# A change to a kernel

A Trainium2 kernel in raw Bass. Each change is traced through the code before it is run; then its result is given, and at the end why.

## The inputs

From the reference program:

~~~python
kernel_name = 'mk_recurrent_d2_jaxref_r8_56ee85'
~~~

The reference program's inputs, by name, type and shape:

~~~text
L0_attn_x: float32 [4, 1024, 128]
L0_attn_Wq: float32 [128, 128]
L0_attn_Wk: float32 [128, 128]
L0_attn_Wv: float32 [128, 128]
L0_attn_Wproj: float32 [128, 128]
L0_attn_lq1: float32 [8]
L0_attn_lk1: float32 [8]
L0_attn_lq2: float32 [8]
L0_attn_lk2: float32 [8]
L0_ffn_w_gate: float32 [352, 128]
L0_ffn_w_up: float32 [352, 128]
L0_ffn_w_down: float32 [128, 352]
L1_attn_Wq: float32 [128, 128]
L1_attn_Wk: float32 [128, 128]
L1_attn_Wv: float32 [128, 128]
L1_attn_Wo: float32 [128, 128]
L1_attn_norm_const: float32 [1, 16, 1, 1]
L1_ffn_wg: float32 [8, 128]
L1_ffn_w1: float32 [8, 256, 128]
L1_ffn_w3: float32 [8, 256, 128]
L1_ffn_w2: float32 [8, 128, 256]
~~~

## The kernel

This version passes the check below. Parts that the changes do not touch are left out, as marked.

~~~python
import math
from contextlib import ExitStack, contextmanager
import numpy as np
import concourse.bass as bass
from concourse import mybir
F32 = mybir.dt.float32
F16 = mybir.dt.float16
U32 = mybir.dt.uint32
ALU = mybir.AluOpType
ACT = mybir.ActivationFunctionType
AX = mybir.AxisListType
ds = bass.ds
P = 128
BATCH, T, C = 4, 1024, 128
TILES = BATCH * T // P
GT = 4
GROUPS = TILES // GT
GN = GT * P
HEADS0 = 8
SUB = 2 * HEADS0
HD = 8
QUADS = 4
PAIRS = QUADS // 2
RB = P // QUADS
KB = T // P
QC = 512
NQC = T // QC
INNER = 352
BLK = 16
ICH = [(0, 128), (128, 128), (256, 96)]
HEADS1 = 16
EXPERTS, EI = 8, 256
TB = T // P
FIRST, EARLIER = BATCH - 1, BATCH - 2
# ... lines 35 to 41 stand in the diff
HELD = ((EARLIER * 2 * T - EXPERTS * (P - 1) + P - 1) // P) // BODY
WHOLE = ((FIRST * 2 * T - EXPERTS * (P - 1) + P - 1) // P) // TRIO
PARTS = 4
PARTS_OF = PARTS * EXPERTS
LISTS = (0, HELD * BODY, BODIES * BODY)
LIST = LISTS[2] - LISTS[1]
SOON = 5
BLANK = 11
SPARE = BODY * P
ROUND_MAGIC = 1.5 * 2.0 ** 23
LAMBDA_INIT = 0.8 - 0.6 * math.exp(-0.3 * 4)
RMS_EPS = float(np.finfo(np.float32).eps)
LN_EPS = 1e-5
FP4_SLOPE = 2.0 ** 22 / 6.0
FP4_BASE = 2.0 ** 22 * 4.0 / 3.0
FP4_SHRINK = 1.0 - 2.0 ** -22
class Memory:
    pass
def bcast(ap, axis, n):
    wide = ap.unsqueeze(axis)
    shape = list(wide.shape)
    shape[axis] = n
    return wide.broadcast_to(shape)
def once(eng, sem, count):
    if not (isinstance(count, int) and count <= 0):
        eng.wait_ge(sem, count)
@contextmanager
def phase(nc, label, carried=()):
    sems = list(carried)
    with ExitStack() as ctx:
        def sb(name, cols, dt=F32):
            return ctx.enter_context(nc.sbuf_tensor(f"{label}_{name}", [P, cols], dt))[:, :]
        def bank(name, banks=1, dt=F32):
            return ctx.enter_context(nc.psum_tensor(f"{label}_{name}", [P, banks * (512 if dt == F32 else 1024)], dt))[:, :]
        def sem(name):
            sems.append(nc.alloc_semaphore(name=f"{label}_{name}"))
            return sems[-1]
        yield sb, bank, sem
        nc.clear_and_free_semaphores(sems)
        nc.all_engine_barrier()
def load_x(eng, io, m, b, start=0, end=KB):
    src = io["L0_attn_x"].rearrange("b (t p) c -> b p t c", p=P)[b]
    dst = m.x[:, b * T:(b + 1) * T].rearrange("p (t c) -> p t c", c=C)
    return eng.dma_start(dst[:, start:end], src[:, start:end])
def project_phase(nc, io, m):
    with phase(nc, "project") as (sb, bank, sem), ExitStack() as ctx:
        HQK = 2 * SUB
        stats, moments = sb("stats", GT * 6), sb("moments", GT * 2)
        sdev, rstd, pad, warm = sb("sdev", GT), sb("rstd", GT), sb("pad", 1), sb("root_loaded", 1)
        xn = [sb(f"xn{i}", GN) for i in range(2)]
        xn_t = [sb(f"xn_t{i}", GN) for i in range(2)]
        sq = sb("qk_square", GT * HQK * HD)
        ssum, sroot, rrms = sb("qk_sum", GT * HQK), sb("qk_root", GT * HQK), sb("qk_rrms", GT * HQK)
        qcos, qsin = sb("qk_cos", GT * HQK * HD), sb("qk_sin", GT * HQK * HD)
        rot, unit = ([sb(f"{what}_{n}", GT * SUB * HD) for n in "qk"] for what in ("rotated", "unit"))
        parts = [[sb(f"parts_{n}{i}", GT * SUB * RB, F16) for n in "qk"] for i in range(2)]
        ps_xt = bank("ps_xt")
        ps_qkv = bank("ps_qkv", 4)
        ps_turn = [bank(f"ps_turn{i}", 1, F16) for i in range(2)]
        FP4 = 6 * P + INNER
        fp4_power, fp4_ratio = sb("fp4_power", FP4), sb("fp4_ratio", FP4)
        fp4_amax, fp4_scale, fp4_inverse = (sb(f"fp4_{n}", FP4 // BLK) for n in ("amax", "scale", "inverse"))
        ps_w = bank("ps_w")
        fp4_step = [sem(f"fp4_step{i}") for i in range(8)]
        w_turned, w_kept = sem("w_turned"), [sem(f"w_kept{j}") for j in range(3)]
        x_in, fp4_in = [sem(f"x_in{b}") for b in range(1, BATCH)], sem("fp4_in")
        x_first, att_in, rope_in, small_in = [sem(f"x_first{i}") for i in range(2)], sem("att_in"), sem("rope_in"), sem("small_in")
# ... lines 109 to 112 left out
        for gu in range(2):
            jobs.append([(fp4_ratio[0:r, (3 * gu + i) * P:(3 * gu + i + 1) * P], r, P) for i, (_, r) in enumerate(ICH)])
# ... lines 115 to 126 left out
        rotated, unit_made = ([sem(f"{what}_{n}") for n in "qk"] for what in ("rotated", "unit_made"))
# ... lines 128 to 131 left out
        qk_psum = qkv4[:, :, 0:2 * C].rearrange("p t (h d) -> p t h d", d=HD)
# ... lines 133 to 139 left out
        def run(eng, body, after=lambda u: None):
# ... lines 141 to 151 left out
        def qk_home(group, q):
            g, odd = group
            dst = m.qk[:, ds((g - odd) * (QUADS * T) + q * 2 * T, 2 * T)].rearrange("p (w n) -> p w n", w=2)
            return dst[:, :, odd * GN:(odd + 1) * GN], ps_turn[q % 2].rearrange("p (w n) -> p w n", w=2)
        LAST_GROUP = (GROUPS - 1, (GROUPS - 1) % 2)
        def first_products(group):
            return group is not None and isinstance(group[0], int) and group[0] == 0
        block = ctx.enter_context(nc.Block())
        @block.vector
        def _(dve):
# ... lines 162 to 185 left out
            def statistics(group):
                g, odd = group
                once(dve, normed, g)
                if isinstance(g, int) and g < 2:
                    dve.wait_ge(x_first[g], 16)
                if isinstance(g, int) and g == 2:
                    for seq in range(1, BATCH):
                        dve.wait_ge(x_in[seq - 1], 16)
                for j in range(GT):
                    ins = nc.vector.bn_stats(stats[:, 6 * j:6 * j + 6], m.x[:, ds(g * GN + j * P, P)])
# ... lines 196 to 201 left out
            def normalise(group):
# ... lines 203 to 208 left out
                for j in range(GT):
                    ins = nc.vector.tensor_scalar(xn[odd][:, j * P:(j + 1) * P], m.x[:, ds(g * GN + j * P, P)],
# ... lines 211 to 218 left out
            def turn_half(group, h):
                g, odd = group
                tiles = slice(h * GT // 2, (h + 1) * GT // 2)
                if h == 0 and isinstance(g, int) and g == 0:
# ... lines 223 to 265 left out
            def after(u):
# ... lines 267 to 276 left out
                if u == GROUPS:
# ... lines 278 to 282 left out
                    for i, (_, r) in enumerate(ICH):
# ... lines 284 to 293 left out
        def _(sp):
# ... lines 295 to 306 left out
            with sp.Fori(0, GROUPS // 2) as it:
                for half in range(2):
                    sp.wait_ge(normed, 2 * it + half + 1)
                    sp.dma_start(m.xn[:, ds((2 * it + half) * GN, GN)], xn[half]).then_inc(xn_saved[half], 16)
# ... lines 311 to 314 left out
        def _(pool):
# ... lines 316 to 335 left out
            nc.gpsimd.affine_select(out=m.ident, in_=m.ident, compare_op=ALU.not_equal, fill=1.0, base=0,
                                    pattern=[[-1, P]], channel_multiplier=1).then_inc(ident_made, 1)
            heads = m.block_mask.rearrange("p (h d) -> p h d", d=HD)
            nc.gpsimd.affine_select(out=heads, in_=heads, compare_op=ALU.is_ge, fill=0.0, base=0,
                                    pattern=[[-HD, HEADS1], [0, HD]], channel_multiplier=1).then_inc(const_made, 1)
            pool.wait_ge(const_made, 3)
            nc.gpsimd.affine_select(out=heads, in_=heads, compare_op=ALU.is_ge, fill=0.0, base=HD - 1,
                                    pattern=[[HD, HEADS1], [0, HD]], channel_multiplier=-1)
            run(pool, body)
        @block.scalar
        def _(act):
# ... lines 347 to 350 left out
            def square(group, h):
# ... lines 352 to 354 left out
                nc.scalar.activation(sq.rearrange("p (t c) -> p t c", t=GT)[:, tiles], qkv4[:, tiles, 0:2 * C],
                                     ACT.Square).then_inc(squared, 1)
                dst = m.v[:, ds((g - odd) * (T // 2), T)].rearrange("p (w t d) -> p t w d", w=PAIRS, d=C // PAIRS)
                nc.scalar.activation(dst[:, odd * GT + h * GT // 2:odd * GT + (h + 1) * GT // 2],
                                     qkv4[:, tiles, 2 * C:3 * C].rearrange("p t (w d) -> p t w d", d=C // PAIRS),
# ... lines 360 to 425 left out
        def _(pe):
            def stay_awake(n):
                for _ in range(n):
# ... lines 429 to 441 left out
            def body(a, b, c, d):
                if b:
                    g, odd = b
                    if isinstance(g, int) and g == 0:
                        pe.wait_ge(v_centred, 1)
                    pe.wait_ge(xt_kept, g + 1)
                    for h in range(2):
                        once(pe, half_turned[h], g)
                        once(pe, v_kept[h], g)
                        for j in range(h * GT // 2, (h + 1) * GT // 2):
                            ins = nc.tensor.matmul(qkv4[:, j, 0:3 * C], xn_t[odd][:, j * P:(j + 1) * P],
                                                   m.att_w[:, 0:3 * C], start=True, stop=True)
                        ins.then_inc(qkv_made[h], 1)
                if d:
                    g, odd = d
                    if isinstance(g, int) and g == 0:
# ... lines 458 to 480 left out
            def turn_weights(j):
                at = 0
                for src, rows, cols in jobs[j]:
                    ins = nc.tensor.transpose(ps_of[j][0:cols, at:at + rows], src, m.ident[0:rows, 0:rows])
                    at += rows
# ... lines 486 to 488 left out
            for _ in range(4):
# ... lines 490 to 536 left out
def attention_phase(nc, io, m):
    with phase(nc, "attend") as (sb, bank, sem), ExitStack() as ctx:
# ... lines 539 to 562 left out
        zeros = sb("zeros", ROW)
        ring = [bank(f"ring{i}", 2) for i in range(3)]
# ... lines 565 to 570 left out
        s_made, exp_made = ([[sem(f"{n}{k}_{p}") for p in range(2)] for k in range(NU)] for n in ("s_made", "exp_made"))
# ... lines 572 to 612 left out
        def _(sp):
# ... lines 614 to 617 left out
            def clear(a):
                sp.dma_start(blank[ds(a, 1)].rearrange("a p r c -> (a p) r c"), bcast(zeros, 1, BLANK)).then_inc(slots_blank, 16)
            sp.wait_ge(zero_made, 1)
            with sp.Fori(1, ITER - 1) as it:
                for slot in range(2):
                    sp.wait_ge(s_made[NU - 1][1], 2 * it + slot + 1)
                    sp.dma_start(qk_slot[slot], m.qk[:, ds((2 * it + slot + 2) * 2 * T, 2 * T)]).then_inc(qk_staged[slot], 16)
# ... lines 625 to 630 left out
        def _(pool):
            def stage_v(it, slot):
                src = m.v[:, ds(it * AO, AO)].rearrange("p (j h d) -> p j h d", h=QUADS, d=2 * HD)
# ... lines 634 to 639 left out
            def mask(it, k):
                slot, u = divmod(k, NU)
                for pair in range(2):
                    pool.wait_ge(exp_made[u][pair], 2 * it + slot + 1)
                    pool.sem_inc(mask_go, 1)
                    for _, _, at, _ in UNITS[u][1]:
                        edge = probs(k, pair)[:, :, at:at + P]
                        ins = nc.gpsimd.affine_select(out=edge, in_=edge, compare_op=ALU.is_ge, fill=0.0, base=0,
                                                      pattern=[[0, 2], [1, P]], channel_multiplier=-1)
                    ins.then_inc(masked[u], 1)
            def square_heads(it):
                once(pool, head_var_made, it)
                pool.wait_ge(o_joined[NQC - 1], it + 1)
                ao = m.ao[:, ds(it * AO, AO)]
# ... lines 654 to 686 left out
        def _(act):
# ... lines 688 to 703 left out
            def place(it, n):
# ... lines 705 to 710 left out
                if (i := at_tile(n, DOWN + 1, 0)) is not None:
                    act.wait_ge(down_made, 4 * it + i + 1)
                    nc.scalar.activation(ty, ps_f[:, 0:P], ACT.Tanh, scale=0.25).then_inc(ty_made, 1)
                    if isinstance(it, int) and it == ITER - 1 and i >= GT - 2:
# ... lines 715 to 717 left out
        def _(dve):
            def divide_o(it, slot, qc):
# ... lines 720 to 725 left out
                if slot == 1:
                    dve.wait_ge(o_divided[qc], 2 * it + 2)
                    both = m.ao[:, ds(it * AO + qc * NOB * 2 * HD, NOB * 2 * HD)].rearrange("p (c d) -> p c d", d=2 * HD)
                    nc.vector.tensor_tensor(both, dst, o_scaled[qc].rearrange("p (c d) -> p c d", d=2 * HD),
                                            ALU.add).then_inc(o_joined[qc], 1)
            def round_x(it, part):
                ins = fp4_part(nc, dve, part, m.xn[:, ds(it * GN, GN)], x_buf, xq, 1e-12, xq_step, it + 2)
# ... lines 733 to 748 left out
            def place(it, n):
# ... lines 750 to 755 left out
                if isinstance(it, int) and it == 0:
# ... lines 757 to 780 left out
                if (i := at_tile(n, DOWN + 1, 2)) is not None:
                    dve.wait_ge(ty_made, 4 * it + i + 1)
                    nc.vector.scalar_tensor_tensor(out=m.g0[:, ds(it * GN + i * P, P)], in0=ty, scalar=1.0, in1=ps_f[:, 0:P],
# ... lines 784 to 786 left out
                for part, (step, tick) in enumerate(((6, 3), (7, 0), (8, 0), (11, 3), (12, 0), (16, 3), (18, 0))):
                    if n == 4 * step + tick and not (isinstance(it, int) and it == ITER - 1):
# ... lines 789 to 791 left out
                if isinstance(it, int) and it == ITER - 1 and n == FIRST_REC:
                    dve.wait_ge(first_dev_made, 1)
                    nc.vector.reciprocal(first_rec, first_dev).then_inc(first_rec_made, 1)
                if n == LATE:
                    if isinstance(it, int) and it == ITER - 1:
# ... lines 797 to 799 left out
                    nc.vector.tensor_reduce(m.head_var[:, ds(it * NH, NH)], head_sq.rearrange("p (n d) -> p n d", d=2 * HD),
# ... lines 801 to 808 left out
        def _(pe):
            def wait_free(it, *use):
# ... lines 811 to 814 left out
                if user[0] == "x":
                    if not (isinstance(it, int) and it == 0):
# ... lines 817 to 833 left out
            def stay_awake(n):
                for _ in range(n):
                    nc.tensor.matmul(ps_o[:, 0:P], m.ident, m.ident, start=True, stop=True)
            def scores(it, k, pair):
                slot, u = divmod(k, NU)
                qc, segs = UNITS[u]
                first = isinstance(it, int) and it == 0
# ... lines 841 to 845 left out
                for j, off, at, cols in segs:
                    for s in range(2):
                        rows = slice(RB * (2 * pair + s), RB * (2 * pair + s + 1))
                        ins = nc.tensor.matmul(dst[:, s * QC + at:s * QC + at + cols], qk[rows, T + j * P:T + (j + 1) * P],
                                               qk[rows, qc * QC + off:(qc + 1) * QC], start=True, stop=True)
# ... lines 851 to 871 left out
            def gate(it, i):
                first = isinstance(it, int) and it == 0
# ... lines 874 to 880 left out
            def turn_hidden(it, i):
                if isinstance(it, int) and it == 0 and i == 0:
# ... lines 883 to 894 left out
            def place(it, n):
                k, tick = divmod(n, 4)
                first = isinstance(it, int) and it == 0
# ... lines 898 to 921 left out
            for _ in range(14):
# ... lines 923 to 927 left out
def load_tile(sp, m, s, t):
    return copy_tile(sp, m, s, sp.value_load(m.tile_place[0:1, ds(t, 1)], min_val=0, max_val=PLACES - 1))
def copy_tile(sp, m, s, place):
    src = m.slots.rearrange("(n p) c -> n p c", p=P)[ds(place, 1)].rearrange("a p c -> (a p) c")
    return sp.dma_start(m.x_pairs[s // TRIO][:, s % TRIO * ROW:(s % TRIO + 1) * ROW], src)
def scatter_rows(pool, m, rows, scattered):
    for t, c in rows:
        u, j = divmod(t, TB)
        pool.indirect_dma_start(m.slots, bass.IndirectOffsetOnAxis(m.slot_index[u][c][:, j:j + 1], 0),
                                m.rows[c][:, t * ROW:(t + 1) * ROW], None).then_inc(scattered, 16)
def linear_stage(nc, io, m, sb, bank, sem):
# ... lines 939 to 947 left out
    qk_sq = sb("qk_square", HT * 2 * C)
    qk = sb("qk1", TB * 2 * C)
# ... lines 950 to 954 left out
    order, logit, rest = (sb(n, LG) for n in ("expert_order", "logits", "logits_rest"))
# ... lines 956 to 958 left out
    before, earlier = sb("tokens_before", P), sb("parts_before", PARTS_OF * PARTS_OF)
    before16, ones16 = sb("tokens_before16", P, F16), sb("ones16", P, F16)
    tile_no, tile_nof = sb("tile_number_int", LIST, U32), sb("tile_number", LIST)
    own_no, own_nof = sb("own_number_int", 2, U32), sb("own_number", 2)
    tile_sel, tile_exp = sb("tile_select", 2 * PARTS_OF), sb("tile_expert", BODIES * BODY)
# ... lines 964 to 968 left out
    base = sb("part_base", PARTS_OF + 1)
    lead = [sb("lead", EXPERTS * EXPERTS), xt]
    tile_off = sb("tile_offset", LIST)
    digit, word, carry = sb("digit", BODIES * BODY), sb("body_word", BODIES), sb("carried_word", BODIES)
    after = sb("next_expert", BODIES, U32)
# ... lines 974 to 983 left out
    row_marked = sem("row_marked")
# ... lines 985 to 990 left out
    lists_made, counted, tile_offs = sem("lists_made"), sem("counted"), sem("tile_offs")
# ... lines 992 to 1003 left out
    qk_tile = qk.rearrange("p (t c) -> p t c", c=2 * C)
    batch = lambda x, u: x[:, u * T:(u + 1) * T]
    row = lambda c, t: m.rows[c][:, t * ROW:(t + 1) * ROW]
    token = lambda t: m.rows[0][:, t * ROW:t * ROW + C]
    lead_of = lambda c: m.rows[c].rearrange("p (t c) -> p t c", c=ROW)[:, :, C + 1]
# ... lines 1009 to 1013 left out
    def sync(sp):
# ... lines 1015 to 1017 left out
        rows = [m.rows[c].rearrange("p (t c) -> p t c", c=ROW) for c in range(2)]
        for u in range(BATCH):
# ... lines 1020 to 1023 left out
            sp.dma_start(rows[1][:, u * TB:(u + 1) * TB, 0:C],
                         rows[0][:, u * TB:(u + 1) * TB, 0:C]).then_inc(row_copied, 16)
    def vector(dve):
# ... lines 1027 to 1107 left out
        def norm_qk(u, part):
# ... lines 1109 to 1115 left out
            nc.vector.scalar_tensor_tensor(out=dst, in0=bcast(nrec.rearrange("p (t h) -> p t h", t=HT), 3, HD), scalar=1e12,
                                           in1=bank_pair(part)[:, :, 0:2 * C].rearrange("p t (h d) -> p t h d", d=HD),
# ... lines 1118 to 1151 left out
        def lead_parts(g):
# ... lines 1153 to 1155 left out
            next(nc.vector.tensor_tensor(base[:, 0:B].rearrange("p (s e) -> p s e", e=EXPERTS),
                                         until[:, 0:B].rearrange("p (s e) -> p s e", e=EXPERTS),
                                         bcast(first_base, 1, B // EXPERTS), ALU.add), g, 2)
            nc.vector.tensor_tensor(jump[:, 0:V], base[:, 1:V + 1], base[:, 0:V], ALU.subtract)
# ... lines 1160 to 1191 left out
        by_body = tile_exp.rearrange("p (b s) -> p b s", s=BODY)
# ... lines 1193 to 1195 left out
        def spell_words(g):
            lo, hi = LISTS[g] // BODY, LISTS[g + 1] // BODY
# ... lines 1198 to 1201 left out
            word_step(nc.vector.tensor_tensor(carry[:, lo:hi], by_body[:, lo:hi, BODY - 2], by_body[:, lo:hi, BODY - 1], ALU.add), g, 2)
            word_step(nc.vector.tensor_scalar(word[:, lo:hi], word[:, lo:hi], float(EXPERTS ** 2), None, ALU.mult), g, 3)
        def spell_bodies(g):
            lo, hi = LISTS[g] // BODY, LISTS[g + 1] // BODY
            one, last = max(lo, 1), max(lo - 1, 0)
            word_step(nc.vector.scalar_tensor_tensor(out=word[:, one:hi], in0=carry[:, one - 1:hi - 1],
                                                     scalar=float(EXPERTS) ** (2 - BODY), in1=word[:, one:hi],
# ... lines 1209 to 1211 left out
            word_step(nc.vector.tensor_scalar(after[:, last:hi - 1], after[:, last:hi - 1], 3 * (BODY + 2), None,
# ... lines 1213 to 1241 left out
        for i in range(BODY):
            nc.vector.memset(digit.rearrange("p (b s) -> p b s", s=BODY)[:, :, i], float(EXPERTS ** i))
# ... lines 1244 to 1248 left out
        nc.vector.memset(base[:, PARTS_OF:PARTS_OF + 1], float(EXPERTS * ROOM))
# ... lines 1250 to 1258 left out
        nc.vector.tensor_copy(own_nof, own_no)
        nc.vector.tensor_copy(tile_nof, tile_no).then_inc(const_made, 1)
        dve.wait_ge(const_made, 5)
        dve.wait_ge(ones_made, 1)
        def turn(u, heads=True, tokens=True, result=True):
            first_choice(u)
            if result:
                mask_kv(u - 1)
            second_logits(u)
            norm_sums(u, 0)
            second_choice(u)
            norm_qk(u, 0)
            if tokens:
                gate(u + 1)
            norm_sums(u, 1)
            if not tokens:
                count_first()
                lead_parts(0)
                end_parts(0)
                code_tiles(0)
            norm_qk(u, 1)
            norm_sums(u, 2)
            if tokens:
                stat(u + 1)
            if not tokens:
                place_tiles(0)
            norm_qk(u, 2)
            if tokens:
                norm_terms(u + 1)
            norm_sums(u, 3)
            if not tokens:
                spell_words(0)
            if u >= EARLIER:
                hold(u - EARLIER)
            place_pairs(u)
            if tokens:
                norm_end(u + 1)
            norm_qk(u, 3)
            if heads:
                turn_heads(u + 2)
        run(dve, turn)
        spell_bodies(0)
        mask_kv(FIRST)
        return list_rest
    def gpsimd(pool):
        def scatter(u, part):
            paced_by, count = [(index_made, u + 1), (qk_normed[3], u + 1), (kv_masked, u + 1), (nsum_made[0], u + 2),
                               (qk_normed[0], u + 2), (nsum_made[1], u + 2), (qk_normed[1], u + 2),
                               (nsum_made[2], u + 2)][part]
            pool.wait_ge(paced_by, count)
            pool.wait_ge(row_copied, 16 * (u + 1))
            pool.wait_ge(index_made, u + 1)
            pool.sem_inc(scatter_go, 1)
            pairs = [(u * TB + part, c) for c in range(2)]
            scatter_rows(pool, m, pairs, scattered[u])
# ... lines 1314 to 1319 stand in the diff
        nc.gpsimd.iota(own_no, pattern=[[SQUARE, 2]], base=0, channel_multiplier=1).then_inc(numbers_made, 1)
        pool.wait_ge(const_made, 2)
        nc.gpsimd.affine_select(out=before, in_=before, compare_op=ALU.is_ge, fill=0.0, base=-1,
                                pattern=[[1, P]], channel_multiplier=-1).then_inc(const_made, 1)
        parts = earlier.rearrange("p (a b) -> p a b", b=PARTS_OF)
        nc.gpsimd.affine_select(out=parts, in_=parts, compare_op=ALU.is_ge, fill=0.0, base=-1,
                                pattern=[[1, PARTS_OF], [-1, PARTS_OF]], channel_multiplier=0).then_inc(const_made, 1)
        def heads_ready(u):
            pool.wait_ge(hrstd_made, u)
            normalise_heads(nc.gpsimd, m, u, hrstd[:, u * NH:(u + 1) * NH], y[u - 1]).then_inc(head_normed, 1)
        def turn(u, heads=True, tokens=True, result=True):
            if u >= 1:
                for part in range(TB):
# ... lines 1333 to 1339 stand in the diff
    def scalar(act):
        def dev(u):
            act.wait_ge(mom_made, u + 1)
            nc.scalar.activation(sdev, moments.rearrange("p (t k) -> p t k", k=2)[:, :, 1], ACT.Sqrt,
                                 bias=m.eps_ln[:, 0:1]).then_inc(sdev_made, 1)
        def norm(u):
            act.wait_ge(shift_made, u + 1)
            for h in range(2 if u else 1):
                for j in half(h)[:TB if h == 0 else TB // 2 - SHARE]:
                    ins = nc.scalar.activation(token(u * TB + j), m.x[:, u * T + j * P:u * T + (j + 1) * P], ACT.Identity,
                                               bias=shift[:, j:j + 1], scale=rstd[:, j:j + 1])
                ins.then_inc(normed[h], 1)
        def keep_x(u, h):
            cols = slice(h * T // 2, (h + 1) * T // 2)
            act.wait_ge(x_turned[h], u + 1)
            nc.scalar.activation(xt[:, cols], ps_f[:, cols], ACT.Copy).then_inc(xt_kept[h], 1)
        def square_qk(u, part):
            act.wait_ge(qkv_made[part], u + 1)
            if part >= 1:
                act.wait_ge(nsum_made[part - 1], u + 1)
            else:
                once(act, nsum_made[QKV - 1], u)
            nc.scalar.activation(qk_sq.rearrange("p (t c) -> p t c", t=HT), bank_pair(part)[:, :, 0:2 * C],
                                 ACT.Square).then_inc(qk_squared[part], 1)
            nc.scalar.activation(v[:, part * HT * P:(part + 1) * HT * P].rearrange("p (t c) -> p t c", t=HT),
                                 bank_pair(part)[:, :, 2 * C:3 * C], ACT.Copy).then_inc(v_kept[part], 1)
        def root_qk(u, part):
            act.wait_ge(nsum_made[part], u + 1)
            nc.scalar.activation(nroot, nsum, ACT.Sqrt).then_inc(nroot_made[part], 1)
        def keep_kvo(u):
            act.wait_ge(kvo_made, u + 1)
            nc.scalar.activation(kvo, ps_b[:, P:2 * P], ACT.Copy).then_inc(kvo_kept, 1)
        def keep_q(u):
            act.wait_ge(q_turned, u + 1)
            nc.scalar.activation(q_t, ps_b, ACT.Copy).then_inc(qt_kept, 1)
        def keep_s(u):
            act.wait_ge(s_made, u + 1)
            nc.scalar.activation(batch(m.s1, u), ps_b, ACT.Copy).then_inc(s_kept, 1)
        nc.scalar.activation(hdev, m.head_var, ACT.Sqrt, bias=m.eps_head[:, 0:1],
                             scale=HEAD_SCALE).then_inc(hdev_made, 1)
        dev(0), norm(0), keep_x(0, 0), keep_x(0, 1), square_qk(0, 0), root_qk(0, 0)
        def turn(u, heads=True, tokens=True, result=True):
            square_qk(u, 1)
            root_qk(u, 1)
            if result:
                keep_s(u - 1)
            square_qk(u, 2)
            root_qk(u, 2)
            if tokens:
                dev(u + 1)
            square_qk(u, 3)
            if tokens:
                norm(u + 1)
            root_qk(u, 3)
            if tokens:
# ... lines 1395 to 1410 left out
    def tensor(pe):
        def stay_awake(n):
            for _ in range(n):
# ... lines 1414 to 1443 left out
        def project_qkv(u, part):
# ... lines 1445 to 1448 left out
            for j in range(HT):
                tile = part * HT + j
                ins = nc.tensor.matmul(bank_pair(part)[:, j, 0:3 * C], xt[:, tile * P:(tile + 1) * P], m.att_w[:, 4 * P:7 * P],
# ... lines 1452 to 1465 left out
        def multiply_kv(u, part):
# ... lines 1467 to 1473 left out
            for j in range(part * HT, (part + 1) * HT):
                ins = nc.tensor.matmul(ps_b[:, 0:P], v[:, j * P:(j + 1) * P], qk_tile[:, j, C:2 * C],
# ... lines 1476 to 1478 left out
        def turn_q(u):
            pe.wait_ge(kvo_kept, u + 1)
            pe.wait_ge(route, routed(u, 13))
            for j in range(TB):
                ins = nc.tensor.transpose(ps_b[:, j * P:(j + 1) * P], qk_tile[:, j, 0:C], m.ident)
# ... lines 1484 to 1486 left out
            nc.tensor.matmul(ps_b[:, P:2 * P], kv, m.att_w[:, 7 * P:8 * P], start=True, stop=True).then_inc(kvo_made, 1)
        def attend(u):
            pe.wait_ge(qt_kept, u + 1)
            for j in range(TB):
                ins = nc.tensor.matmul(ps_b[:, j * P:(j + 1) * P], q_t[:, j * P:(j + 1) * P], kvo, start=True, stop=True)
            ins.then_inc(s_made, 1)
        project(0)
        for _ in range(24):
            nc.tensor.matmul(ps_b[:, 512:512 + P], m.ident, m.ident, start=True, stop=True)
        turn_x(0)
        route_logits(0), project_qkv(0, 0)
        def turn(u, heads=True, tokens=True, result=True):
            if tokens:
                project(u + 1)
            project_qkv(u, 1)
            if result:
                attend(u - 1)
            project_qkv(u, 2)
            count_ranks(u)
            project_qkv(u, 3)
            for part in range(QKV - 1):
                multiply_kv(u, part)
            if tokens:
                turn_x(u + 1)
                route_logits(u + 1)
            multiply_kv(u, QKV - 1)
            if tokens:
                project_qkv(u + 1, 0)
                stay_awake(2)
                multiply_kvo(u)
                stay_awake(3)
                turn_q(u)
        def last(what):
            if what == "multiplied":
                multiply_kvo(FIRST)
            if what == "turned":
                turn_q(FIRST)
            if what == "attended":
                attend(FIRST)
        run(pe, turn)
        return last
    stage = Memory()
    stage.sync, stage.vector, stage.gpsimd, stage.scalar, stage.tensor = sync, vector, gpsimd, scalar, tensor
    stage.lists_made, stage.words_made, stage.scattered, stage.w_loaded, stage.s_kept = (
        lists_made, words_made, scattered, w_loaded, s_kept)
    stage.wide = [*y, prod]
    stage.long = [qk, xt, v]
    stage.banks = [ps_c[:, i * 512:(i + 1) * 512] for i in range(4)] + [ps_f[:, 512:], ps_f[:, 0:512], ps_b[:, 0:512], ps_b[:, 512:]]
    return stage
def expert_stage(nc, io, out, m, L, sb, bank, sem):
    SB, APART = BODY, 2
    TT = 4
    HANDS, LINE = TILES // TT, 4
    AMID = 2
    EARLY = HELD - 1
# ... lines 1542 to 1552 stand in the diff
    res = cut(m.g0, 0, (HANDS, TT * P))
    ps_h, ps_x = L.banks[0:3], L.banks[3:5]
    ps_y = L.banks[5:7]
    spare_made = sem("spare_made")
    share_made, weight_made = ([sem(f"{n}{i}") for i in range(2)] for n in ("share_made", "weight_made"))
    x_loaded = [sem(f"x_loaded{i}") for i in range(2)]
    x_turned = [sem(f"x_turned{i}") for i in range(SB)]
    xt_kept, w_kept, h_made, silu_made, a_made, y_made, y_kept = (
        sem(n) for n in (
            "xt_kept", "w_kept", "h_made", "silu_made", "a_made", "y_made", "y_kept"))
    goal_kept, goal_set, y_sent = ([sem(f"{n}{i}") for i in range(2)] for n in ("goal_kept", "goal_set", "y_sent"))
    res_made = [sem(f"res_made{k}") for k in range(HANDS)]
    y_loaded, summed, ty_made, scaled, stored = (
        [sem(f"{n}{k}") for k in range(LINE)] for n in (
            "y_loaded", "summed", "ty_made", "scaled", "stored"))
    send_go = sem("send_go")
    y_v = m.outputs[SPARE:SPARE + 2 * BATCH * T].rearrange("(n p) c -> p n c", p=P)
    out_v = out.rearrange("b (t p) c -> p (b t) c", p=P)
    by_tile = lambda x: x.rearrange("p (t c) -> p t c", c=C)
    x_tile = lambda s: x_in[s // TRIO][:, s % TRIO * ROW:s % TRIO * ROW + C]
    choice = lambda k, w: y_in[k % LINE].rearrange("p (t w c) -> p t w c", w=2, c=C)[:, :, w]
    tile = lambda x, k, j: x[k % LINE][:, j * P:(j + 1) * P]
# ... lines 1575 to 1580 stand in the diff
        def expert(i):
            if i not in known:
                known[i] = (word >> (3 * i)) & (EXPERTS - 1)
            return known[i]
        return expert
    def run(eng, pairs, rest, apart=1, listed=HELD - 1, known=lambda: None):
        pairs(0, first=True)
        for b in range(1, apart):
            pairs(b)
        if apart < listed:
            with eng.Fori(apart, listed) as b:
                pairs(b)
        known()
        with eng.Fori(listed, BODIES - AMID) as b:
            pairs(b)
        for n in range(AMID):
            b = BODIES - AMID + n
            kept = pairs(b, end=b == BODIES - 1, part=n)
        rest(BODIES - 1, kept)
    def hand_at(part, s, late):
        k, rest = divmod(BODY * part + s - late, 2) if part is not None else (-1, 0)
        return k if rest == 0 and 0 <= k < 2 * AMID else None
    ends = range(2 * AMID, HANDS)
    WITHIN = 2 * AMID - 1
    def sync(sp):
        def load_next(b, of=(0, 1)):
            for i in of:
                places = [sp.value_load(m.tile_place[0:1, ds(BODY * (b + 1) + s, 1)], min_val=0, max_val=PLACES - 1)
                          for s in range(TRIO * i, TRIO * i + TRIO)]
                sp.wait_ge(x_turned[TRIO * i + TRIO - 1], b + 1)
                sp.wait_ge(goal_kept[i], b + 1)
                sp.wait_ge(share_made[i], b + 1)
                for j in range(TRIO):
                    copy_tile(sp, m, TRIO * i + j, places[j]).then_inc(x_loaded[i], 16)
        def load_y(k):
            once(sp, summed[k % LINE], k // LINE)
            sp.dma_start(by_tile(y_in[k % LINE]), y_v[:, 2 * k * TT:2 * (k + 1) * TT]).then_inc(y_loaded[k % LINE], 16)
        def store(k):
            sp.wait_ge(res_made[k], 1)
            sp.dma_start(out_v[:, k * TT:(k + 1) * TT], by_tile(res[k])).then_inc(stored[k % LINE], 16)
        OLD = SEEN // BODY
        def rows_of(u):
            sp.wait_ge(L.scattered[u], 16 * 2 * TB)
        for u in range(EARLIER):
            rows_of(u)
        sp.wait_ge(L.lists_made, 1)
        for s in range(BODY):
            load_tile(sp, m, s, s).then_inc(x_loaded[s // TRIO], 16)
        load_next(0)
        with sp.Fori(1, HELD - 1) as b:
            load_next(b)
        sp.wait_ge(L.lists_made, 2)
        rows_of(EARLIER)
        with sp.Fori(HELD - 1, WHOLE // 2 - 1) as b:
            load_next(b)
        load_next(WHOLE // 2 - 1, of=(0,))
        rows_of(FIRST)
        load_next(WHOLE // 2 - 1, of=(1,))
        with sp.Fori(WHOLE // 2, OLD + 1) as b:
            load_next(b)
        load_next(OLD + 1, of=(0,))
        for i in range(2):
            sp.wait_ge(y_sent[i], 16 * TRIO * ((-(-SEEN // TRIO) + 1 - i) // 2))
        load_y(0)
        load_next(OLD + 1, of=(1,))
        for k in range(1, 2 * AMID + 2):
            load_y(k)
        for k in range(2 * AMID - 1):
            store(k)
        for i in range(2):
            sp.wait_ge(y_sent[i], 16 * TRIO * BODIES)
        load_y(6), load_y(7)
        for k in range(2 * AMID - 1, HANDS):
            store(k)
        for i in range(2):
            sp.wait_ge(x_loaded[i], 16 * TRIO * BODIES)
        for k in range(LINE):
            sp.wait_ge(y_loaded[k], 16 * HANDS // LINE)
            sp.wait_ge(stored[k], 16 * HANDS // LINE)
    def prepare(pool):
        nc.gpsimd.iota(spare, pattern=[[P, BODY]], base=0, channel_multiplier=1).then_inc(spare_made, 1)
    def gpsimd(pool):
        def send(b, i):
            pool.wait_ge(goal_set[i], b + 1)
# ... lines 1665 to 1672 stand in the diff
            for i in range(2):
                n = 2 * b + i
                scatter_rows(pool, m, later[n * len(later) // (2 * EARLY):(n + 1) * len(later) // (2 * EARLY)], L.scattered[FIRST])
                send(b, i)
        with pool.Fori(EARLY, BODIES - 1) as b:
            for i in range(2):
                send(b, i)
        for i in range(2):
            send(BODIES - 1, i)
    def vector(dve, list_rest):
        def activate(b, s):
            c = s % 3
            dve.wait_ge(silu_made, nth(b, s))
            nc.vector.tensor_tensor(act_e[c], silu[c], ps_h[c][:, EI:2 * EI], ALU.mult).then_inc(a_made, 1)
        def keep_goal(b, i):
            dve.wait_ge(x_loaded[i], 16 * TRIO * (b + 1))
            nc.vector.tensor_tensor(goal[:, ds(BODY * b + TRIO * i, TRIO)],
                                    x_in[i].bitcast(U32).rearrange("p (j c) -> p j c", c=ROW)[:, :, C],
                                    spare[:, TRIO * i:TRIO * (i + 1)], ALU.max).then_inc(goal_kept[i], 1)
        def weigh(b, i):
            dve.wait_ge(share_made[i], b + 1)
            nc.vector.tensor_scalar(weight[i], share[i], 1.0, None, ALU.add).then_inc(weight_made[i], 1)
        def keep_y(b, s):
# ... lines 1696 to 1707 stand in the diff
            nc.vector.tensor_tensor(by_tile(y_sum[k % LINE]), choice(k, 0), choice(k, 1), ALU.add).then_inc(summed[k % LINE], 1)
        def finish(k):
            dve.wait_ge(ty_made[k % LINE], k // LINE + 1)
            nc.vector.tensor_tensor(res[k], ty[k % LINE], tokens(m.s1, k), ALU.mult).then_inc(scaled[k % LINE], 1)
            dve.wait_ge(scaled[k % LINE], k // LINE + 1)
            nc.vector.tensor_tensor(res[k], res[k], tokens(m.x, k), ALU.add).then_inc(res_made[k], 1)
        def pairs(b, first=False, end=False, part=None):
            for s in range(SB):
                if s % TRIO == 0:
                    keep_goal(b, s // TRIO)
                activate(b, s)
                if isinstance(b, int) and b < APART:
                    list_rest(b, s)
                if s % TRIO == 1:
                    weigh(b, s // TRIO)
                if s >= 2:
                    keep_y(b, s - 2)
                elif not first:
                    keep_y(b - 1, SB + s - 2)
                if (k := hand_at(part, s, 4)) is not None and k < WITHIN:
                    sum_choices(k)
                if (k := hand_at(part, s, 6)) is not None and k < WITHIN - 1:
                    finish(k)
        def rest(b, kept):
            for s in (SB - 2, SB - 1):
                keep_y(b, s)
            sum_choices(WITHIN)
            finish(WITHIN - 1)
            for k in ends[:2]:
                sum_choices(k)
            for k in (WITHIN, *ends[:2]):
                finish(k)
            for k in ends[2:]:
                sum_choices(k)
            for k in ends[2:]:
                finish(k)
        dve.wait_ge(spare_made, 1)
        run(dve, pairs, rest, apart=APART)
    def scalar(act, last):
        def keep_x(b, s):
            act.wait_ge(x_turned[s], b + 1)
            nc.scalar.activation(x_t[s % 3], ps_x[s % 2][:, 0:P], ACT.Copy).then_inc(xt_kept, 1)
        def keep_w(b, s, expert):
            once(act, h_made, nth(b, s - 3))
            nc.scalar.activation(w_now[s % 3], m.w13[:, ds(expert * (2 * EI), 2 * EI)], ACT.Copy).then_inc(w_kept, 1)
        def share_out(b, i):
            act.wait_ge(x_loaded[i], 16 * TRIO * (b + 1))
            once(act, weight_made[i], b)
            nc.scalar.activation(share[i], x_in[i].rearrange("p (j c) -> p j c", c=ROW)[:, :, C + 1], ACT.Tanh,
                                 scale=0.5).then_inc(share_made[i], 1)
        def gate(k):
            act.wait_ge(summed[k % LINE], k // LINE + 1)
            nc.scalar.activation(ty[k % LINE], y_sum[k % LINE], ACT.Silu, scale=0.5).then_inc(ty_made[k % LINE], 1)
        def pairs(b, first=False, end=False, part=None):
            expert = experts(act, b)
            for s in range(SB):
                if s % TRIO == 0:
                    share_out(b, s // TRIO)
                act.wait_ge(h_made, nth(b, s))
                nc.scalar.activation(silu[s % 3], ps_h[s % 3][:, 0:EI], ACT.Silu).then_inc(silu_made, 1)
# ... lines 1768 to 1788 left out
        act.wait_ge(L.w_loaded, 32)
        act.wait_ge(L.words_made, WORD_STEPS)
# ... lines 1791 to 1795 left out
        run(act, pairs, rest, listed=HELD - 2, known=lambda: act.wait_ge(L.words_made, 2 * WORD_STEPS))
    def tensor(pe, last):
        def turn_x(b, s):
            if s % TRIO == 0:
                pe.wait_ge(x_loaded[s // TRIO], 16 * TRIO * (b + 1))
# ... lines 1801 to 1810 left out
        def down(b, s, expert):
            pe.wait_ge(a_made, nth(b, s))
            once(pe, y_kept, nth(b, s - 2))
            for c in range(2):
                ins = nc.tensor.matmul(ps_y[s % 2][:, 0:P], act_e[s % 3][:, c * P:(c + 1) * P],
                                       m.w2[:, ds(expert * EI + c * P, P)], start=c == 0, stop=c == 1)
            ins.then_inc(y_made, 1)
        def pairs(b, first=False, end=False, part=None):
            expert = experts(pe, b)
            for s in range(SB):
# ... lines 1821 to 1830 left out
                if first and s == 3:
                    pe.wait_ge(L.s_kept, BATCH)
# ... lines 1833 to 1846 left out
        pe.wait_ge(L.w_loaded, 32)
        pe.wait_ge(L.words_made, WORD_STEPS)
        run(pe, pairs, rest, known=lambda: pe.wait_ge(L.words_made, 2 * WORD_STEPS))
# ... lines 1850 to 1853 left out
def routed_phase(nc, io, out, m):
    with phase(nc, "routed") as (sb, bank, sem), ExitStack() as ctx:
        def named(make, stage):
            return lambda name, *rest: make(f"{stage}_{name}", *rest)
        L = linear_stage(nc, io, m, *(named(f, "linear") for f in (sb, bank, sem)))
        E = expert_stage(nc, io, out, m, L, *(named(f, "expert") for f in (sb, bank, sem)))
        block = ctx.enter_context(nc.Block())
        @block.sync
        def _(sp):
            L.sync(sp)
            E.sync(sp)
        @block.vector
        def _(dve):
            list_rest = L.vector(dve)
            E.vector(dve, list_rest)
        @block.gpsimd
        def _(pool):
            E.prepare(pool)
            L.gpsimd(pool)
            E.gpsimd(pool)
        @block.scalar
        def _(act):
            last = L.scalar(act)
            E.scalar(act, last)
        @block.tensor
        def _(pe):
            last = L.tensor(pe)
            E.tensor(pe, last)
def build(nc, io, out):
    with ExitStack() as ctx:
        def sb(name, cols, dt=F32, ctx=ctx):
            return ctx.enter_context(nc.sbuf_tensor(name, [P, cols], dt))[:, :]
        m = Memory()
        m.slots = nc.dram_tensor("slots", (PLACES * P, ROW), F32, kind="Internal").ap()
        m.outputs = nc.dram_tensor("expert_outputs", (SPARE + 2 * BATCH * T, C), F32, kind="Internal").ap()
# ... lines 1889 to 1905 left out
        m.w13, m.w2, m.wg = sb("w13", EXPERTS * 2 * EI), sb("w2", EXPERTS * EI), sb("wg", EXPERTS)
        m.s1 = sb("attn1_out", BATCH * T)
        m.rows = [sb(f"rows{c}", TILES * ROW) for c in range(2)]
        m.slot_index = [[sb(f"slot_index{u}_{c}", TB, U32) for c in range(2)] for u in range(BATCH)]
        m.tile_place = sb("tile_place", BODIES * BODY, U32)
        m.x_pairs = [sb(f"x_pairs{i}", TRIO * ROW) for i in range(2)]
        m.body_experts = sb("body_experts", BODIES, U32)
# ... lines 1913 to 1922 left out
def laid_out(given):
    subs = [given[n].reshape(PAIRS, QUADS, 2, HD, C).transpose(0, 2, 1, 3, 4).reshape(C, C).T
            for n in ("L0_attn_Wq", "L0_attn_Wk")]
    proj = given["L0_attn_Wproj"].T.reshape(PAIRS, QUADS, 2 * HD, C).transpose(1, 0, 2, 3).reshape(C, C)
    att = [*subs, given["L0_attn_Wv"].T, proj, *(given[n].T for n in ("L1_attn_Wq", "L1_attn_Wk", "L1_attn_Wv", "L1_attn_Wo"))]
    up = np.concatenate([given["L1_ffn_w1"], given["L1_ffn_w3"]], axis=1)
    down = given["L1_ffn_w2"].reshape(EXPERTS, C, EI // P, P)
    return {"att_w_laid": np.concatenate(att, axis=1), "w13_laid": up.transpose(2, 0, 1).reshape(C, EXPERTS * 2 * EI),
            "w2_laid": down.transpose(3, 0, 2, 1).reshape(P, EXPERTS * EI), "wg_laid": given["L1_ffn_wg"].T}
def kernel(**inputs):
# ... lines 1933 to 1943 left out
    for name, a in arrays.items():
        io[name] = nc.dram_tensor(name, a.shape, F32, kind="ExternalInput").ap()
    out = nc.dram_tensor("out", (BATCH, T, C), F32, kind="ExternalOutput").ap()
    build(nc, io, out)
    return run_bass_kernel_spmd(nc, [arrays], core_ids=[0]).results[0]["out"]
~~~

## The check

Each version is built for the chip and then run in the instruction-level simulator with its race detector on. The run must end, and the outputs must be finite and agree with the reference within bounds. A version can fail by a data race, a semaphore race, a deadlock, NaN or inf, wrong values, a read of memory that it has not written, or a refusal by the build. The simulator fills memory that was never written with NaN and refuses most reads of bytes that still belong to an earlier tile.

## Change 1, to the kernel above

~~~diff
--- before.py
+++ after.py
@@ -35,7 +35,7 @@
 ROOM = BATCH * TB
 PLACES = EXPERTS * (ROOM + 1)
 SEEN = (FIRST * 2 * T + EXPERTS * (P - 1)) // P
-ROW = C + 2
+ROW = C + 8
 BODY = 6
 TRIO = BODY // 2
 BODIES = -(-((BATCH * 2 * T + EXPERTS * (P - 1)) // P) // BODY)
@@ -1314,6 +1314,7 @@
         for c in range(2):
             nc.gpsimd.iota(m.rows[c].bitcast(U32).rearrange("p (t c) -> p t c", c=ROW)[:, :, C], pattern=[[2 * P, TILES]],
                            base=SPARE + c * P, channel_multiplier=1).then_inc(row_marked, 1)
+            nc.gpsimd.memset(m.rows[c].rearrange("p (t c) -> p t c", c=ROW)[:, :, C + 2:ROW], 0.0).then_inc(row_marked, 1)
         nc.gpsimd.memset(before, 1.0).then_inc(const_made, 1)
         nc.gpsimd.memset(earlier, 1.0).then_inc(const_made, 1)
         nc.gpsimd.iota(tile_no, pattern=[[1, LIST]], base=0, channel_multiplier=0)
@@ -1333,7 +1334,7 @@
                     scatter(u - 1, part)
         for u in range(1, BATCH):
             heads_ready(u)
-        pool.wait_ge(row_marked, 2)
+        pool.wait_ge(row_marked, 4)
         run(pool, turn)
         pool.wait_ge(row_copied, 16 * BATCH)
         pool.wait_ge(index_made, BATCH)
@@ -1542,11 +1543,12 @@
     share, weight = ([sb(f"{n}{i}", TRIO) for i in range(2)] for n in ("share", "weight"))
     x_in = m.x_pairs
     cut = lambda x, at, n: [x[:, at + i * n[1]:at + (i + 1) * n[1]] for i in range(n[0])]
-    _, silu, act_e, y_out = (cut(x, 0, (3, EI)) if n == 3 else cut(x, 0, (2, TRIO * P)) for x, n in zip(L.wide, (3, 3, 3, 2)))
+    y_last, silu, act_e, y_out = (cut(x, 0, (3, EI)) if n == 3 else cut(x, 0, (2, TRIO * P)) for x, n in zip(L.wide, (2, 3, 3, 2)))
+    y_out = [*y_out, *y_last]
     w_now = cut(m.y_t, 0, (2, 2 * EI)) + cut(m.att_w, 0, (1, 2 * EI))
     x_t = cut(L.wide[2], 3 * EI, (2, P)) + cut(L.wide[3], 2 * TRIO * P, (1, P))
     goal, spare = sb("goal", BODIES * BODY, U32), sb("spare_row", BODY, U32)
-    goal_now = [sb(f"goal_now{i}", TRIO, U32) for i in range(2)]
+    goal_now = [sb(f"goal_now{i}", TRIO, U32) for i in range(4)]
     y_in = cut(m.ao, 0, (LINE, 2 * TT * P))
     y_sum = cut(L.long[0], 0, (LINE, TT * P))
     ty = cut(L.long[1], 0, (LINE // 2, TT * P)) + cut(L.long[2], 0, (LINE // 2, TT * P))
@@ -1575,6 +1577,8 @@
     tokens = lambda x, k: x[:, k * TT * P:(k + 1) * TT * P]
     def nth(b, s):
         return SB * b + s + 1
+    def hold_of(b, i):
+        return i + 2 if isinstance(b, int) and b == BODIES - 1 else i
     def experts(eng, b):
         word = eng.value_load(m.body_experts[0:1, ds(b, 1)], min_val=0, max_val=EXPERTS ** (SB + 3) - 1)
         known = {}
@@ -1665,8 +1669,8 @@
             for j in range(TRIO):
                 pool.wait_ge(y_kept, nth(b, TRIO * i + j))
                 pool.sem_inc(send_go, 1)
-                pool.indirect_dma_start(m.outputs, bass.IndirectOffsetOnAxis(goal_now[i][:, j:j + 1], 0),
-                                        y_out[i][:, j * P:(j + 1) * P], None).then_inc(y_sent[i], 16)
+                pool.indirect_dma_start(m.outputs, bass.IndirectOffsetOnAxis(goal_now[hold_of(b, i)][:, j:j + 1], 0),
+                                        y_out[hold_of(b, i)][:, j * P:(j + 1) * P], None).then_inc(y_sent[i], 16)
         scatter_rows(pool, m, [(FIRST * TB + j, c) for j in range(SOON) for c in range(2)], L.scattered[FIRST])
         later = [(t, c) for t in range(FIRST * TB + SOON, TILES) for c in range(2)]
         for b in range(EARLY):
@@ -1696,12 +1700,13 @@
             dve.wait_ge(y_made, nth(b, s))
             if s % TRIO == 0:
                 i = s // TRIO
-                once(dve, y_sent[i], 16 * TRIO * b)
+                if hold_of(b, i) == i:
+                    once(dve, y_sent[i], 16 * TRIO * b)
                 dve.wait_ge(goal_kept[i], b + 1)
-                nc.vector.tensor_tensor(goal_now[i], goal[:, ds(BODY * b + TRIO * i, TRIO)], spare[:, TRIO * i:TRIO * (i + 1)],
+                nc.vector.tensor_tensor(goal_now[hold_of(b, i)], goal[:, ds(BODY * b + TRIO * i, TRIO)], spare[:, TRIO * i:TRIO * (i + 1)],
                                         ALU.max).then_inc(goal_set[i], 1)
             dve.wait_ge(weight_made[s // TRIO], b + 1)
-            nc.vector.tensor_scalar(y_out[s // TRIO][:, s % TRIO * P:(s % TRIO + 1) * P], ps_y[s % 2][:, 0:P],
+            nc.vector.tensor_scalar(y_out[hold_of(b, s // TRIO)][:, s % TRIO * P:(s % TRIO + 1) * P], ps_y[s % 2][:, 0:P],
                                     weight[s // TRIO][:, s % TRIO:s % TRIO + 1], None, ALU.mult).then_inc(y_kept, 1)
         def sum_choices(k):
             dve.wait_ge(y_loaded[k % LINE], 16 * (k // LINE + 1))
~~~

### Trace

1. Hunks in order.
 - `ROW = C + 8`: the row width goes from 130 to 136. It touches `m.rows`, `m.x_pairs`, `m.slots` and the attention `zeros` tile.
 - A `nc.gpsimd.memset` of columns `C + 2:ROW` of `m.rows[c]`, incrementing `row_marked`.
 - `pool.wait_ge(row_marked, 4)` replaces 2.
 - `y_last` is cut from `L.wide[0]` as two pieces of 384 columns. `y_out` becomes four buffers and `goal_now` four tiles.
 - `hold_of(b, i)` gives `i + 2` for the literal last body, else `i`.
 - `send` reads through `hold_of`.
 - `keep_y` writes through `hold_of`, and for the last body skips `once(dve, y_sent[i], 16 * TRIO * b)`.

2. Constants. `SEEN` = (6144 + 1016)//128 = 55. `BODIES` = ceil((9208//128)/6) = ceil(71/6) = 12. So the last body is b = 11, with list tiles 66 to 71; body 10 holds tiles 60 to 65. `SPARE` = 6·128 = 768 rows.

3. Row width. Do all printed users follow `ROW`? `copy_tile`, `scatter_rows`, `x_tile`, `lead_of`, `token`, `keep_goal` and `share_out` all index with `ROW`, and the marker and lead stay at C and C + 1. Growth per partition is 2·32·6·4 = 1536 bytes for `m.rows`, 2·3·6·4 = 144 for `x_pairs` and 24 for `zeros`. The total cannot be formed from the printed lines. The growth is small.

4. Padding. Who writes columns C+2..C+7 before a scatter reads them? The new memset does, on Pool. The iota writes column C only, so the two do not overlap. Increments per c are one iota and one memset, over two c: 4. `pool.wait_ge(row_marked, 4)` stands before `run(pool, turn)`, where the scatters begin, so all four have landed by then. The sync copy into `rows[1]` touches columns `0:C` only. This closes.

5. `y_last`. `L.wide` is `[*y, prod]`, four entries, and `heads_ready(u)` names `y[u - 1]` for u = 1, 2, 3. So `wide[0]` is `y[0]`, which the old code discarded as `_`. Two pieces of 3·128 end at column 768, the extent the other cuts use. Its linear-stage contents concern sequence 1's heads. The DVE's first write to it follows `dve.wait_ge(y_made, nth(11, 0))`, and TensorE, which completes matmuls in order, raises that count long after the linear stage. `x_t` uses `wide[2]` and `wide[3]` beyond column 768. No printed line conflicts.

6. Does every call resolve `hold_of` alike? On DVE, body 11 is reached as an int: `b = BODIES - AMID + n` with n = 1, and `rest(BODIES - 1, kept)`. At its start `keep_y(b - 1, SB + s - 2)` passes int 10, giving `i`. Inside `Fori(listed, BODIES - AMID)`, b is a register and stops at 9. On Pool, `Fori(EARLY, BODIES - 1)` covers up to 10 by register, and `send(BODIES - 1, i)` passes int 11. Producer and consumer both use buffers 2 and 3 for body 11 only. `goal_set` and `y_kept` counts are unchanged.

7. Semaphore values without the skipped wait. `y_sent[i]` now takes body 10's and body 11's increments together. Can a waiter be met wrongly? The sync engine waits for 16·3·10 = 480 on i = 0 and 16·3·9 = 432 on i = 1. Body 10 is still gated by `y_sent[i] >= 480`, so neither wait can be filled by body 11 in place of earlier ones. The final waits are 16·3·12 = 576, the full total. No count is ambiguous.

8. What else did the skipped wait order? It also held body 11's scatters behind the landing of body 10's. Both write `m.outputs`. Can they name the same row? The destination is `goal`, made by `ALU.max` of the row's marker and `spare`. The markers start at `SPARE`, so a real row goes to a row of its own at 768 or above. A blank row goes to `spare[:, s]`, which the iota `pattern=[[P, BODY]]` makes 128·s + p. That value depends on slot and partition, not on body. Hence a blank row at slot s, partition p in body 10 and one at the same place in body 11 both write row 128·s + p of `m.outputs`.

9. Do such pairs occur? The 8192 choices fill 64 tiles if exact. Eight experts with partial last tiles bring the count to about 68, and at most 71 by the `BODIES` formula. List places after that are blank tiles, so place 71, slot 5 of body 11, always is, and places 68 to 70 usually are. The final sequence adds about two to three tiles per expert, each expert ending in a partial tile. Tiles 62 to 65 (slots 2 to 5 of body 10) therefore very probably include a partial one, whose blank tail meets the blank tile at the same slot in body 11. The exact fill depends on the drawn inputs, and the list-placing lines are partly left out.

10. Is there another ordering between those two DMAs?
 - In `send`, Pool waits on `goal_set` and `y_kept`; neither reflects the landing of body 10's scatters.
 - On DVE, the last `y_sent` waits are body 10's, for 480, which cover bodies 0 to 9.
 - On sync, `load_next(OLD + 1, of=(1,))` with `OLD` = 9 comes after waits of 480 and 432, again not body 10. The 576 waits come after the sends.
 - Could the common Pool queue suffice? The Trainium skill's DMA page says two DMAs on the same engine or queue are not ordered in their writes and names the completion semaphore as the ordering a kernel has. No wait remains.

11. Check against the old form. Within a body the six scatters run unordered, but the six spare columns keep their rows apart; across bodies, `once(dve, y_sent[i], 16 * TRIO * b)` kept equal slots apart. The diff duplicates `y_out` and `goal_now` but not the spare rows of `m.outputs`. The bytes there are never read by `y_v`, which starts at `SPARE`, so output values should stay right. The fault is write against write in DRAM.

12. Weighing. Padding, indices, counts and SBUF reuse close on printed lines. What remains is unordered writes of bodies 10 and 11 to shared spare rows, which nearly any draw should produce. The forecast is a data race on `m.outputs`. The remaining doubt is whether this draw's blank rows overlap and whether the detector follows indirect writes by row.

Verdict before the run: it fails with a data race (chance of passing: 14 in 100).

### Result

The version failed with a data race.

~~~text
RaceCondition: Single-core race (core 0)
WRITE(expert_outputs) without proper synchronization with prior op WRITE(expert_outputs) that updates routed_expert_y_sent1 to 496, but this WRITE only waited on routed_expert_y_sent1 >= 480 since its last clear or decrement (32 increments before that are not counted). Both are SDMA packets (numbered per (queue, engine) ring, over the whole run, in the order their producers registered them): prior is packet #127 on SWDGE queue 0 (qPoolDynamic) engine 14; current is packet #133 on SWDGE queue 0 (qPoolDynamic) engine 14: same ring (engine 14), but no packet from #127 up to (not including) #133 c [cut]
Prior Instruction I-5973 :  PL DMACopy out=[dt.float32@expert_outputs_set:[[128, 8960], [1, 128]]] in=[dt.float32@routed_linear_gated_set+384:[[1024, 128], [1, 128]], dt.uint32@routed_expert_goal_now1_set:[[3, 128], [1, 1]], R[Pool_last_index_5971]] queue=qPoolDynamic mode=Copy oob_is_err=True cce_op=AluOpType.bypass single_packet=False ant_dge_precooked=False  update:S[routed_expert_y_sent1]+=16
Current Instruction I-6011 :  PL DMACopy out=[dt.float32@expert_outputs_set:[[128, 8960], [1, 128]]] in=[dt.float32@routed_linear_head_normed1_set+384:[[1024, 128], [1, 128]], dt.uint32@routed_expert_goal_now3_set:[[3, 128], [1, 1]], R[Pool_last_index_6009]] queue=qPoolDynamic mode=Copy oob_is_err=True cce_op=AluOpType.bypass single_packet=False ant_dge_precooked=False  update:S[routed_expert_y_sent1]+=16
~~~

## Trying a fix

Step 8 found it. The prior write (`goal_now1`, 496 = 480 + 16) is slot 3 of body 10; the current one (`goal_now3`) is slot 3 of body 11, six packets later; the message is cut there. Body 11 needs spare rows of its own; restoring the wait would undo the overlap.

~~~diff
--- before.py
+++ after.py
@@ -48,5 +48,5 @@
 SOON = 5
 BLANK = 11
-SPARE = BODY * P
+SPARE = 2 * BODY * P
 ROUND_MAGIC = 1.5 * 2.0 ** 23
 LAMBDA_INIT = 0.8 - 0.6 * math.exp(-0.3 * 4)
@@ -1548,5 +1548,5 @@
     w_now = cut(m.y_t, 0, (2, 2 * EI)) + cut(m.att_w, 0, (1, 2 * EI))
     x_t = cut(L.wide[2], 3 * EI, (2, P)) + cut(L.wide[3], 2 * TRIO * P, (1, P))
-    goal, spare = sb("goal", BODIES * BODY, U32), sb("spare_row", BODY, U32)
+    goal, spare = sb("goal", BODIES * BODY, U32), sb("spare_row", 2 * BODY, U32)
     goal_now = [sb(f"goal_now{i}", TRIO, U32) for i in range(4)]
     y_in = cut(m.ao, 0, (LINE, 2 * TT * P))
@@ -1663,5 +1663,5 @@
             sp.wait_ge(stored[k], 16 * HANDS // LINE)
     def prepare(pool):
-        nc.gpsimd.iota(spare, pattern=[[P, BODY]], base=0, channel_multiplier=1).then_inc(spare_made, 1)
+        nc.gpsimd.iota(spare, pattern=[[P, 2 * BODY]], base=0, channel_multiplier=1).then_inc(spare_made, 1)
     def gpsimd(pool):
         def send(b, i):
@@ -1704,5 +1704,6 @@
                     once(dve, y_sent[i], 16 * TRIO * b)
                 dve.wait_ge(goal_kept[i], b + 1)
-                nc.vector.tensor_tensor(goal_now[hold_of(b, i)], goal[:, ds(BODY * b + TRIO * i, TRIO)], spare[:, TRIO * i:TRIO * (i + 1)],
+                nc.vector.tensor_tensor(goal_now[hold_of(b, i)], goal[:, ds(BODY * b + TRIO * i, TRIO)],
+                                        spare[:, TRIO * hold_of(b, i):TRIO * (hold_of(b, i) + 1)],
                                         ALU.max).then_inc(goal_set[i], 1)
             dve.wait_ge(weight_made[s // TRIO], b + 1)
~~~

In body 11 the second `ALU.max` lifts blank rows to 768 through 1535, while real rows start at 1536, so bodies 10 and 11 share no row. Semaphore counts stay. The spare tile grows by 24 bytes per partition and `m.outputs` by 768 rows. A left-out line that assumes the old `SPARE`, or another race hidden behind this one, is the remaining doubt, and a small one. Chance of passing: 86 in 100.

The patched version passed the check.

The pass confirms that separate spare rows remove the reported race and that no other fault shows in this check; the patched version was not run on a chip. The patch cures the fault. It adds no wait, so body 11 still skips its wait on `y_sent`, and it gives up only 768 rows of `m.outputs` and six columns of `spare`. The padding of `ROW` was not tested alone.

## Why change 1 failed

The rule that decides the case is that two DMAs on one queue are not ordered in their writes, so writes to shared rows need a wait on the first DMA's completion; it is on the Trainium skill's DMA page. Before the change, `once(dve, y_sent[i], 16 * TRIO * b)` asked for 528 in body 11 and so held its scatters behind body 10's. By the printed code only the checker objects: the one printed reader, `y_v`, starts at `SPARE`.

The trace in hindsight. Steps 8 and 10 decided it, and they hold: same slot, same spare row in two bodies, and no wait above 480 before the send. Step 9 was an estimate resting on left-out list-placing lines. The result settles that doubt, since slot 3 of bodies 10 and 11 collides in this draw, and also the doubt whether the checker follows indirect writes closely enough to report it. The patched version passed with only the spare rows separated, which agrees with step 11.

To carry over. When extra buffers let a change drop a wait on DMA completions, check the DMA's destination rows too, including dummy rows shared between iterations, because the same queue does not order their writes.
